# A change to a kernel

A Trainium2 kernel in raw Bass. Each change is traced through the code before it is run; then its result is given, and at the end why.

## The inputs

From the reference program:

~~~python
kernel_name = 'mk_hybrid_d1_jaxref_r8_f8b460'
~~~

The reference program's inputs, by name, type and shape:

~~~text
L0_attn_a_x: float32 [4, 1024, 128]
L0_attn_a_Wqkv: float32 [128, 384]
L0_attn_a_bqkv: float32 [384]
L0_attn_a_Wout: float32 [128, 128]
L0_attn_a_bout: float32 [128]
L0_attn_b_W_qkv: float32 [128, 384]
L0_attn_b_b_qkv: float32 [384]
L0_attn_b_W_out: float32 [128, 128]
L0_attn_b_b_out: float32 [128]
L0_ffn_w_gate: int32 [384, 128]
L0_ffn_w_up: int32 [384, 128]
L0_ffn_w_down: int32 [128, 384]
~~~

## The kernel

This version passes the check below. Parts that the changes do not touch are left out, as marked.

~~~python
from contextlib import ExitStack
import concourse.bass as bass
from concourse import mybir
from concourse.alu_op_type import AluOpType as ALU
ACT = mybir.ActivationFunctionType
F32 = mybir.dt.float32
BF16 = mybir.dt.bfloat16
F32R = mybir.dt.float32r
I32 = mybir.dt.int32
AX_X = mybir.AxisListType.X
P = 128
B, S, E, H = 4, 1024, 128, 16
HD = E // H
HIDDEN = 384
FB = HIDDEN // P
EPS = 1e-5
DEQUANT = 1.0 / 127.0
# ... lines 18 to 20 left out
TILES = B * S // P
CHUNK = 512
TPC = CHUNK // P
CHUNKS = B * S // CHUNK
KB = S // P
HG = 4
GROUPS = H // HG
WINDOWS = B * GROUPS
PARTS = 2
PD = PARTS * HD
TILE_ROWS = 64
PAIRS = HG // 2
GUARD_ROW = 2 * PD
SHIFT_PARTS = 2
SHIFT_ROW = TILE_ROWS - SHIFT_PARTS
JOB_ROWS = SHIFT_ROW
SCORE_ROWS = TILE_ROWS
VH = HD + 1
VW = KB * HG * VH
VPAD = 32 - VH
BUFS = 3
RING = 3
PROBS = 6
# ... lines 44 to 50 stand in the diff
        for f in range(2):
            for j in ([0, 3, 2, 1] if causal and f == 0 else range(KB)):
                c0 = max(0, j * P - f * CHUNK) if causal else 0
                if c0 < CHUNK:
# ... lines 55 to 67 left out
        cut = len(stream) if cut is None else cut
# ... lines 69 to 85 left out
        for i, (dw, s) in enumerate(self.turn_steps):
            if (dw, s) == (0, self.half_end[0] + 2):
                self.turn_ends[i].append((0, "norm", 0))
            if (dw, s) == (1, 1):
                self.turn_ends[i].append((0, "norm", 1))
            for jw, x in (y for slot in self.turn_jobs[i] for y in slot):
                if self.ends_half(x):
# ... lines 93 to 99 stand in the diff
                start = k + 4 + lead if x[0] == 0 else start
            if k in due:
                events.append(due.pop(k))
            elif start is not None and k >= start and (k - start) % 3 == 0 and units:
                events.append(units.pop(0))
        self.before = events + units + list(due.values())
        self.project_at = project_at
# ... lines 107 to 113 stand in the diff
        self.jobs_before, self.jobs_turn = cut, len(jobs)
        self.jobs_all = WINDOWS * len(stream)
        assert self.units_turn % 2 == 0
# ... lines 117 to 129 stand in the diff
        def sb(name, shape, dt):
            return ctx.enter_context(nc.sbuf_tensor(name, shape, dt))
        def sem(name):
            return ctx.enter_context(nc.semaphore(name))
        psum = ctx.enter_context(nc.psum_tensor("psum", [P, 8, CHUNK], F32))
        x = sb("x", [P, TILES, E], F32)
        first_stats = sb("first_stats", [P, TILES, 6], F32)
        first_moments = sb("first_moments", [P, 6, TILES], F32)
# ... lines 138 to 140 left out
        xn = sb("xn", [P, 2, TPC, E], F32)
# ... lines 142 to 148 left out
        qop = sb("qop", [P, BUFS, 2, PAIRS, CHUNK], F32)
        kop = sb("kop", [P, BUFS, PAIRS, S], F32)
        probs = sb("probs", [P, PROBS, 2, CHUNK], F32)
        junk = sb("junk", [P, RING, CHUNK], BF16)
# ... lines 153 to 158 stand in the diff
        att_raw = sb("att_raw", [P, 2, TPC, HG, VH], F32)
        rden = sb("rden", [P, 2, TPC, HG], F32)
        att = sb("att", [P, WINDOWS, KB, HG * HD], F32)
        ot = sb("ot", [P, TPC, E], F32)
# ... lines 163 to 166 left out
        bias_row = sb("bias_row", [1, 2, 4, E], F32)
        bqk = sb("bqk", [P, 2, 2], F32)
        bvo = sb("bvo", [P, 2, 2, E], F32)
        early = probs[:].rearrange("p u h q -> p (u h q)")
        wsize = 3 * FB * P
        wint = early[:, 0:wsize].bitcast(I32).rearrange("p (k c d) -> p k c d", k=3, c=FB)
        wflt = early[:, wsize:2 * wsize].rearrange("p (k c d) -> p k c d", k=3, c=FB)
        wqkv_raw = early[:, 2 * wsize:2 * wsize + 6 * E].rearrange("p (l n) -> p l n", l=2)
        bias_raw = early[0:1, 2 * wsize + 6 * E:2 * wsize + 12 * E].rearrange("p (l n) -> p l n", l=2)
        wffn = sb("wffn", [P, 3, FB, P], F32)
        ident = sb("ident", [P, P], F32)
        ident_bf = sb("ident_bf", [P, P], BF16)
        ones = sb("ones", [1, P], F32)
# ... lines 180 to 187 stand in the diff
        v_set = sem("v_set")
        operands_zeroed = sem("operands_zeroed")
        ones_ready = sem("ones_ready")
        wqkv_ready = sem("wqkv_ready")
        wflt_ready = sem("wflt_ready")
        setup_psum = sem("setup_psum")
        setup_ready = sem("setup_ready")
        moment_steps = [sem(f"moment_steps{k}") for k in range(3)]
        var_ready = [sem(f"var_ready{k}") for k in range(3)]
        rstd_ready = [sem(f"rstd_ready{k}") for k in range(3)]
        xn_ready = [sem(f"xn_ready{k}") for k in range(2)]
        xt_psum = [sem(f"xt_psum{k}") for k in range(2)]
        xt_ready = [sem(f"xt_ready{k}") for k in range(2)]
        qkv_psum = sem("qkv_psum")
        qk_ready = sem("qk_ready")
        part1_ready = sem("part1_ready")
        part2_ready = sem("part2_ready")
# ... lines 205 to 210 stand in the diff
        ring_free = sem("ring_free")
        begun = sem("begun")
        negmax_ready = sem("negmax_ready")
# ... lines 214 to 233 left out
        def wait(eng, s, value):
            if isinstance(value, int) and value <= 0:
                return
            eng.wait_ge(s, value)
# ... lines 238 to 240 left out
        def pipeline(eng, body, first=0):
            for n in range(first, CHUNKS):
                body(n, n % 2, n)
        def stages(layer, m):
            return m + 2 < CHUNKS, 0 <= m + 1 < CHUNKS, m >= 0, m >= 0 and layer == 0
        block = ctx.enter_context(nc.Block())
        @block.sync
# ... lines 248 to 261 stand in the diff
            for l, w in enumerate((wout_a, wout_b)):
                sp.dma_start(wout[:, l, :], w).then_inc(other_weights_loaded, SEM_DMA)
            def store_parts(layer, i, half):
                n = layer * CHUNKS + i * 2 + half
                cols, sequence = slice(half * CHUNK, (half + 1) * CHUNK), bass.ds(i, 1)
                q_dst = q_parts.rearrange("(b g) h (i d) t -> b i (g h) d t", g=GROUPS, d=HD)
                k_dst = k_parts.rearrange("(b g) h (i d) t -> b i (g h) d t", g=GROUPS, d=HD)
                for k, ready in enumerate((part1_ready, part2_ready)):
                    sp.wait_ge(ready, n + 1)
                    sp.dma_start(q_dst[sequence, k, :, :, cols].rearrange("o h d t -> (o h) d t"),
# ... lines 272 to 304 stand in the diff
                    for i in range(2):
                        row, half = TILE_ROWS * i + SHIFT_ROW, SHIFT_PARTS * PAIRS * TPC
                        dst = qop[row:row + SHIFT_PARTS, buf, f]
                        sp.dma_start(dst, shift_rows[half * i:half * (i + 1), f, :]).then_inc(shift_loaded[f], SEM_DMA)
# ... lines 309 to 320 stand in the diff
                        for dw, kind, f in end:
                            if kind == "shift":
                                shift_to_operand(f, (buf + dw) % BUFS, w * plan.units_turn + unit)
# ... lines 324 to 328 left out
            for c in range(CHUNKS):
                sp.wait_ge(x_new, CHUNKS + c + 1)
                sp.dma_start(out_tiles[:, c * TPC:(c + 1) * TPC, :], x[:, c * TPC:(c + 1) * TPC, :]).then_inc(stored, SEM_DMA)
# ... lines 332 to 337 stand in the diff
            nc.gpsimd.memset(key_mask[:], 0.0).then_inc(zeroed, 1)
# ... lines 339 to 344 stand in the diff
            nc.gpsimd.affine_select(out=mask[:, CHUNK - P:], in_=mask[:, CHUNK - P:], compare_op=ALU.is_ge, fill=MASKED, base=0,
                                    pattern=[[-1, P]], channel_multiplier=1).then_inc(zeroed, 1)
            pool.wait_ge(zeroed, 7)
            for i in range(2):
                rows = slice(TILE_ROWS * i, TILE_ROWS * (i + 1))
                nc.gpsimd.affine_select(out=key_mask[rows], in_=key_mask[rows], compare_op=ALU.is_ge, fill=MASKED, base=0,
                                        pattern=[[TILE_ROWS, 2], [-1, P]], channel_multiplier=1).then_inc(zeroed, 1)
                pool.wait_ge(zeroed, 8 + 2 * i)
                nc.gpsimd.affine_select(out=half_ident[rows], in_=half_ident[rows], compare_op=ALU.not_equal, fill=1.0, base=0,
                                        pattern=[[-1, TILE_ROWS]], channel_multiplier=1).then_inc(zeroed, 1)
                pool.wait_ge(zeroed, 9 + 2 * i)
            nc.gpsimd.tensor_copy(ident_bf[:], ident[:]).then_inc(consts_ready, 1)
            def inverse_deviation(k, mo, count):
# ... lines 358 to 376 stand in the diff
                    pool.wait_ge(negmax_ready, half + 1)
                    whole = negmax[:, f, :].rearrange("p (r i t) -> p i r t", r=PAIRS, i=2)
                    nothing = zeros[:].rearrange("p (r i t) -> p i r t", r=PAIRS, i=2)
                    nc.gpsimd.tensor_tensor(shift[:, f, :, 0], whole, nothing, ALU.add).then_inc(shift_begun, 1)
                    pool.wait_ge(shift_begun, half + 1)
# ... lines 382 to 387 stand in the diff
                pool.wait_ge(xn_ready[0], (layer + 1) * CHUNKS)
                nc.gpsimd.tensor_tensor(x[:], x[:], bvo[:, layer, 1:2, :].broadcast_to([P, TILES, E]), ALU.add).then_inc(x_biased, 1)
                def turn(w, buf, ends, copy):
# ... lines 391 to 402 left out
                def middle(n, buf, m):
                    out_stage, _, _, qkv_stage = stages(layer, m)
# ... lines 405 to 407 left out
                    if out_stage:
                        inverse_deviation(1, moments[:, 2], g + 3)
                pipeline(pool, middle, -1)
# ... lines 411 to 423 stand in the diff
                nc.scalar.copy(xt[:, buf, :], psum[:, bank, :]).then_inc(xt_ready[0], 1)
            def take_qk(layer, g, buf, banks):
                for t in range(2):
                    act.wait_ge(qkv_psum, 3 * g + t + 1)
                    if t == 0:
                        wait(act, part2_ready, g - 1)
                    nc.scalar.activation(qk[:, buf, t, :], psum[:, banks + t, :], ACT.Identity,
                                         bias=bqk[:, layer, t:t + 1]).then_inc(qk_ready, 1)
                act.wait_ge(qk_ready, 2 * (g + 1))
# ... lines 433 to 443 stand in the diff
                half_base = layer * 2 * WINDOWS
                def exp_unit(w, wmod, s, pair, unit, static_unit):
                    f, j, c0 = plan.steps[s]
# ... lines 447 to 449 left out
                    if pair == 0:
                        before = w * plan.n + s + 1 - PROBS // 2
                        if not (isinstance(before, int) and before <= 0):
                            act.wait_ge(sums_done, sums_base + before)
# ... lines 454 to 494 left out
                def turn(w, buf, steps, ends, unit, static_unit, between=None):
                    for i, ((dw, s), end) in enumerate(zip(steps, ends)):
# ... lines 497 to 503 left out
                        for jw, kind, f in end:
                            copy_unit(w + jw, kind, f, unit, static_unit)
                            unit, static_unit = unit + 1, static_unit + 1
# ... lines 507 to 523 stand in the diff
                last, last_buf = WINDOWS - 1, (WINDOWS - 1) % BUFS
                unit += last * plan.units_turn
                unit, _ = turn(last, last_buf, plan.turn_steps[:plan.n - plan.turn], plan.last_ends, unit, unit, early_chunk)
                copy_sums(last, 1)
                copy_unit(last, "norm", 1, unit, unit)
                def silu(g, buf, c):
                    act.wait_ge(gate_up_psum, 2 * FB * g + 2 * c + 1)
                    if c == 0:
                        wait(act, down_psum, g)
                    nc.scalar.activation(hid[:, c, :], psum[:, 2 + 2 * (c % 2), :], ACT.Silu).then_inc(silu_ready, 1)
                def middle(n, buf, m):
                    out_stage, ffn_stage, _, qkv_stage = stages(layer, m)
# ... lines 536 to 549 left out
                    if out_stage:
                        copy_ffn_xt(n + 2, 0)
                pipeline(act, middle, -1)
# ... lines 553 to 562 stand in the diff
                nc.vector.tensor_tensor(mo[:, 3], s[:, 1], s[:, 4], ALU.subtract)
                nc.vector.tensor_tensor(mo[:, 4], s[:, 2], s[:, 5], ALU.add).then_inc(moment_steps[k], 1)
                dve.wait_ge(moment_steps[k], 3 * count + 2)
                nc.vector.tensor_scalar(mo[:, 0], mo[:, 2], 0.5, None, ALU.mult)
                nc.vector.tensor_scalar(mo[:, 4], mo[:, 4], 1.0 / E, EPS, ALU.mult, ALU.add)
                nc.vector.scalar_tensor_tensor(out=mo[:, 3], in0=mo[:, 3], scalar=0.25, in1=mo[:, 3],
                                               op0=ALU.mult, op1=ALU.mult).then_inc(moment_steps[k], 1)
                dve.wait_ge(moment_steps[k], 3 * count + 3)
                nc.vector.tensor_tensor(mo[:, 5], mo[:, 3], mo[:, 4], ALU.add).then_inc(var_ready[k], 1)
            def normalise(k, n, mo, column, out, before):
                wait(dve, xt_psum[k], before)
                for t in range(TPC):
                    ins = nc.vector.tensor_scalar(out[:, t, :], x[:, bass.ds(n * TPC + t, 1), :].rearrange("p o e -> p (o e)"),
                                                  mo[:, 0, bass.ds(column + t, 1)], mo[:, 1, bass.ds(column + t, 1)],
                                                  ALU.subtract, ALU.mult)
                ins.then_inc(xn_ready[k], 1)
# ... lines 579 to 582 left out
            def split_chunk(layer, n, buf, v_bank):
                g = layer * CHUNKS + n
                dve.wait_ge(qkv_psum, 3 * (g + 1))
                bv = bvo[:, layer, 0, :].rearrange("p (g c d) -> p g c d", g=GROUPS, d=HD)
                vb = v[:, bass.ds((n - buf) * (GROUPS * VW // 2), GROUPS * VW)].rearrange("p (g k c d) -> p g k c d", g=GROUPS, k=KB, d=VH)
                for t in range(TPC):
                    src = psum[:, v_bank, t * P:(t + 1) * P].rearrange("p (g c d) -> p g c d", g=GROUPS, d=HD)
                    ins = nc.vector.tensor_tensor(vb[:, :, TPC * buf + t, :, 0:HD], src, bv, ALU.add)
                ins.then_inc(v_ready, 1)
                dve.wait_ge(part1_ready, g + 1)
                wait(dve, parts_stored[buf], (g - buf) * (STORES // 2))
                nc.vector.tensor_tensor(parts[:, buf, 1], qk[:, buf], parts[:, buf, 0], ALU.subtract).then_inc(part2_ready, 1)
            def order_columns(l):
# ... lines 596 to 628 stand in the diff
                half_base = layer * 2 * WINDOWS
                def run_job(job, index, static_index):
                    f, c, qb, kh, width, diagonal = job
                    slot = static_index % RING
                    src, dst = psum[:, 4 + slot, 0:width], maxima[:, f, c, qb, kh:kh + 1]
                    dve.wait_ge(ring_full, index + 1)
                    if diagonal:
                        dve.sem_inc(begun, 1)
                        nc.vector.tensor_tensor_reduce(out=junk[:, slot, 0:width], in0=src, in1=mask[:, CHUNK - width:], scale=1.0,
                                                       scalar=LOWEST, op0=ALU.add, op1=ALU.max, accum_out=dst).then_inc(ring_free, 1)
                    else:
                        nc.vector.tensor_reduce(dst, src, AX_X, ALU.max).then_inc(ring_free, 1)
# ... lines 641 to 670 left out
                def turn(w, buf, jobs, ends, index, static_index, unit, between=None):
# ... lines 672 to 698 left out
                    for f, u in norms:
                        invert_denominators(w, f, u)
                        scales.append(f)
                    for f in scales:
                        scale_sums(w, f)
# ... lines 704 to 712 stand in the diff
                        negate_max(due, index - 1)
                    due = job[0] if plan.ends_half(job) else None
                if due is not None:
# ... lines 716 to 721 left out
                _, unit = turn(last, last % BUFS, plan.last_jobs, plan.last_ends, index, index, last * plan.units_turn + unit, early_chunk)
                invert_denominators(last, 1, unit)
                scale_sums(last, 1)
                def middle(n, buf, m):
# ... lines 726 to 750 left out
                    if qkv_stage:
                        if m == 0:
                            dve.wait_ge(vwin_ready, WINDOWS)
                        split_chunk(1, n, buf, 1)
                pipeline(dve, middle, -1)
        @block.tensor
# ... lines 757 to 770 stand in the diff
                return ins
            def transpose_xn(g, buf, bank):
                pe.wait_ge(xn_ready[0], g + 1)
                transpose_tiles(xn[:, buf], bank).then_inc(xt_psum[0], 1)
            def qkv_products(layer, g, buf, qk_banks, v_bank):
                pe.wait_ge(xt_ready[0], g + 1)
                for t in range(2):
                    mm(psum[:, qk_banks + t, :], wqkv[:, layer, t, :], xt[:, buf, :], start=True, stop=True).then_inc(qkv_psum, 1)
                for t in range(TPC):
                    ins = mm(psum[:, v_bank, t * P:(t + 1) * P], xt[:, buf, t * P:(t + 1) * P], wqkv[:, layer, 2, :],
# ... lines 781 to 802 stand in the diff
                half_base = layer * 2 * WINDOWS
                def run_job(lap, buf, job, index, static_index):
                    f, c, qb, kh, width, _ = job
                    slot = 4 + static_index % RING
                    wait(pe, ring_free, index - RING + 1)
# ... lines 808 to 813 stand in the diff
                def scores(w, buf, s, pair, unit, static_unit):
                    f, j, c0 = plan.steps[s]
                    bank = 2 * (static_unit % 2)
                    if s == plan.half_start[f] and pair == 0:
                        pe.wait_ge(shift_loaded[f], (layer * WINDOWS + w + 1) * 2 * SEM_DMA)
                    wait(pe, probs_ready, unit - 1)
                    diagonal = plan.causal and j * P >= f * CHUNK
                    for h in range(2):
                        rows = slice(TILE_ROWS * h, TILE_ROWS * h + SCORE_ROWS)
                        ins = mm(psum[:, bank + h, c0:], kop[rows, buf, pair, j * P:(j + 1) * P].bitcast(F32R),
# ... lines 824 to 880 left out
                def turn(w, buf, lap, steps, jobs, ends, index, static_index, unit, static_unit, between=None):
                    prev = (0, plan.turn - 1, unit - 2)
                    for i, ((dw, s), slots, end) in enumerate(zip(steps, jobs, ends)):
                        for part in range(4):
                            for jw, job in slots[part]:
                                run_job(lap + (buf + jw) // BUFS, (buf + jw) % BUFS, job, index, static_index)
                                index, static_index = index + 1, static_index + 1
# ... lines 888 to 898 left out
                    return index, unit, prev
                index, unit = job_base, unit_base
                for kind, *what in plan.before:
# ... lines 902 to 913 stand in the diff
                        s, pair = what
                        scores(0, 0, s, pair, unit, unit)
                        if s and pair:
# ... lines 917 to 922 left out
                index, unit = index + last * plan.jobs_turn, unit + last * plan.units_turn
                index, unit, prev = turn(last, last_buf, last // BUFS, plan.turn_steps[:plan.n - plan.turn], plan.last_jobs, plan.last_ends,
# ... lines 925 to 975 left out
def kernel(**inputs):
# ... lines 977 to 981 left out
    for name in _INS:
        a = np.ascontiguousarray(inputs[name])
        arrays[f"in_{name}"] = a
        args.append(nc.dram_tensor(f"in_{name}", a.shape, mybir.dt.from_np(a.dtype), kind="ExternalInput").ap())
# ... lines 986 to 989 left out
~~~

## The check

Each version is built for the chip and then run in the instruction-level simulator with its race detector on. The run must end, and the outputs must be finite and agree with the reference within bounds. A version can fail by a data race, a semaphore race, a deadlock, NaN or inf, wrong values, a read of memory that it has not written, or a refusal by the build. The simulator fills memory that was never written with NaN and refuses most reads of bytes that still belong to an earlier tile.

## Change 1, to the kernel above

~~~diff
--- before.py
+++ after.py
@@ -44,7 +44,7 @@
 SLOT_WEIGHTS = (1, 1, 1, 0)
 SEM_DMA = 16
 class Plan:
-    def __init__(self, causal, turn, cut, idle_steps, lead, project_at):
+    def __init__(self, causal, turn, cut, idle_steps, lead, project_at, chunk_jobs):
         self.causal = causal
         self.turn = turn
         self.steps = []
@@ -93,7 +93,13 @@
                     self.turn_ends[i + 1].append((jw, "shift", x[0]))
         units = [("exp", s, pair) for s in range(turn) for pair in range(2)]
         events, due, start = [], {}, None
+        chunk_at = {4 + chunk_jobs * i: ("chunk", 2 + i) for i in range(CHUNKS - 2)} if chunk_jobs else {}
+        weights_at = 4 + chunk_jobs * (CHUNKS - 2)
         for k, x in enumerate(stream[:cut]):
+            if k in chunk_at:
+                events.append(chunk_at[k])
+            if chunk_jobs and k == weights_at:
+                events.append(("weights",))
             events.append(("job", x))
             if self.ends_half(x):
                 due[k + 4] = ("shift", x[0])
@@ -107,7 +113,7 @@
         own = [i for i, (dw, _) in enumerate(self.turn_steps) if dw == 0]
         self.last_jobs = [[[x for x in slot if x[0] == 0] for slot in self.turn_jobs[i]] for i in own]
         self.last_ends = [[x for x in self.turn_ends[i] if x[0] == 0] for i in own]
-        self.units_before = sum(kind != "job" for kind, *_ in self.before)
+        self.units_before = sum(kind in ("shift", "exp") for kind, *_ in self.before)
         self.units_turn = 2 * n + sum(map(len, self.turn_ends))
         self.units_all = (self.units_before + (WINDOWS - 1) * self.units_turn + 2 * len(own)
                           + sum(map(len, self.last_ends)) + 1)
@@ -117,13 +123,14 @@
     def ends_half(self, job):
         f, c, qb, kh, _, _ = job
         return (c, qb, kh) == (HG - 1, TPC - 1, 0 if self.causal and f == 0 else 1)
-PLANS = [Plan(causal=False, turn=3, cut=32 + 22, idle_steps=0, lead=7, project_at=(6, 8, 11)), Plan(causal=True, turn=2, cut=None, idle_steps=1, lead=12, project_at=(2, 4, 8))]
+PLANS = [Plan(causal=False, turn=3, cut=32 + 22, idle_steps=0, lead=7, project_at=(6, 8, 11), chunk_jobs=5), Plan(causal=True, turn=2, cut=None, idle_steps=1, lead=12, project_at=(2, 4, 8), chunk_jobs=0)]
 def transformer_pair_kernel(nc, x_in, wqkv_a, bqkv_a, wout_a, bout_a, wqkv_b, bqkv_b, wout_b, bout_b,
                             w_gate, w_up, w_down, out):
     x_tiles = x_in.rearrange("b (t p) e -> p (b t) e", p=P)
     out_tiles = out.rearrange("b (t p) e -> p (b t) e", p=P)
     STORES = 2 * PARTS * SEM_DMA
-    LOADS = 2 * 7 * SEM_DMA
+    LOADS = 2 * 5 * SEM_DMA
+    LATE_LOADS = 2 * 2 * SEM_DMA
     q_parts = nc.dram_tensor("q_parts", [WINDOWS, HG, PD, S], F32, kind="Internal").ap()
     k_parts = nc.dram_tensor("k_parts", [WINDOWS, HG, PD, S], F32, kind="Internal").ap()
     with ExitStack() as ctx:
@@ -153,6 +160,7 @@
         maxima = sb("maxima", [P, 2, HG, TPC, 2], F32)
         negmax = sb("negmax", [P, 2, HG * TPC], F32)
         zeros = sb("zeros", [P, HG * TPC], F32)
+        one = sb("one", [P, 1], F32)
         shift = sb("shift", [P, 2, 2, SHIFT_PARTS, PAIRS, TPC], BF16)
         shift_rows = sb("shift_rows", [SHIFT_PARTS * HG * TPC, 2, P], F32)
         sums = sb("sums", [P, 2, CHUNK], F32)
@@ -180,8 +188,8 @@
         mask = sb("mask", [P, CHUNK], F32)
         key_mask = sb("key_mask", [P, 2, P], BF16)
         half_ident = sb("half_ident", [P, TILE_ROWS], BF16)
-        x_loaded = [sem(f"x_loaded{k}") for k in range(3)]
-        qkv_weights_loaded = sem("qkv_weights_loaded")
+        x_loaded = [sem(f"x_loaded{k}") for k in range(CHUNKS)]
+        qkv_weights_loaded = [sem(f"qkv_weights_loaded{l}") for l in range(2)]
         other_weights_loaded = sem("other_weights_loaded")
         zeroed = sem("zeroed")
         consts_ready = sem("consts_ready")
@@ -205,6 +213,7 @@
         v_ready = sem("v_ready")
         parts_stored = [sem(f"parts_stored{p}") for p in range(2)]
         operands_loaded = [sem(f"operands_loaded{p}") for p in range(BUFS)]
+        late_operands_loaded = [sem(f"late_operands_loaded{p}") for p in range(BUFS)]
         vwin_ready = sem("vwin_ready")
         x_biased = sem("x_biased")
         ring_full = sem("ring_full")
@@ -248,14 +257,15 @@
         def _(sp):
             def load_x(c, loaded):
                 sp.dma_start(x[:, c * TPC:(c + 1) * TPC, :], x_tiles[:, c * TPC:(c + 1) * TPC, :]).then_inc(loaded, SEM_DMA)
+            def load_qkv_weights(l, w, b, bo):
+                sp.dma_start(wqkv_raw[:, l, :], w).then_inc(qkv_weights_loaded[l], SEM_DMA)
+                sp.dma_start(bias_raw[0:1, l, :], b.rearrange("(o n) -> o n", o=1)).then_inc(qkv_weights_loaded[l], SEM_DMA)
+                sp.dma_start(bias_row[0:1, l, 3, :], bo.rearrange("(o n) -> o n", o=1)).then_inc(qkv_weights_loaded[l], SEM_DMA)
             load_x(0, x_loaded[0])
-            for l, (w, b, bo) in enumerate(((wqkv_a, bqkv_a, bout_a), (wqkv_b, bqkv_b, bout_b))):
-                sp.dma_start(wqkv_raw[:, l, :], w).then_inc(qkv_weights_loaded, SEM_DMA)
-                sp.dma_start(bias_raw[0:1, l, :], b.rearrange("(o n) -> o n", o=1)).then_inc(qkv_weights_loaded, SEM_DMA)
-                sp.dma_start(bias_row[0:1, l, 3, :], bo.rearrange("(o n) -> o n", o=1)).then_inc(qkv_weights_loaded, SEM_DMA)
-            load_x(1, x_loaded[1])
-            for c in range(2, CHUNKS):
-                load_x(c, x_loaded[2])
+            load_qkv_weights(0, wqkv_a, bqkv_a, bout_a)
+            for c in range(1, CHUNKS):
+                load_x(c, x_loaded[c])
+            load_qkv_weights(1, wqkv_b, bqkv_b, bout_b)
             for k, w in enumerate((w_gate, w_up)):
                 sp.dma_start(wint[:, k], w.rearrange("(c p) d -> p c d", p=P)).then_inc(other_weights_loaded, SEM_DMA)
             sp.dma_start(wint[:, 2], w_down.rearrange("d (c p) -> d c p", p=P)).then_inc(other_weights_loaded, SEM_DMA)
@@ -272,33 +282,32 @@
                                  parts[:, half, k, 0, :]).then_inc(parts_stored[half], SEM_DMA)
                     sp.dma_start(k_dst[sequence, k, :, :, cols].rearrange("o h d t -> (o h) d t"),
                                  parts[:, half, k, 1, :]).then_inc(parts_stored[half], SEM_DMA)
-            def load_operands(w, buf):
+            def load_operands(layer, w, buf):
                 q_heads = q_parts[bass.ds(w, 1)].rearrange("o (r i) d t -> i d (o r) t", i=2)
                 k_heads = k_parts[bass.ds(w, 1)].rearrange("o (r i) d t -> i d (o r) t", i=2)
+                def load_queries(i, f, loaded):
+                    for row in (TILE_ROWS * i, TILE_ROWS * i + PD):
+                        sp.dma_start(qop[row:row + PD, buf, f], q_heads[i, :, :, f * CHUNK:(f + 1) * CHUNK]).then_inc(loaded, SEM_DMA)
+                for p in range(2):
+                    sp.wait_ge(parts_stored[p], (layer * B + w // GROUPS + 1) * STORES)
                 for i in range(2):
                     base = TILE_ROWS * i
-                    for f in range(2):
-                        for row in (base, base + PD):
-                            sp.dma_start(qop[row:row + PD, buf, f],
-                                         q_heads[i, :, :, f * CHUNK:(f + 1) * CHUNK]).then_inc(operands_loaded[buf], SEM_DMA)
+                    load_queries(i, 0, operands_loaded[buf])
                     for row, part in ((base, slice(0, PD)), (base + PD, slice(HD, PD)), (base + PD + HD, slice(0, HD))):
                         sp.dma_start(kop[row:row + part.stop - part.start, buf], k_heads[i, part]).then_inc(operands_loaded[buf], SEM_DMA)
+                for i in range(2):
+                    load_queries(i, 1, late_operands_loaded[buf])
             for layer, plan in enumerate(PLANS):
-                for i in range(B // 2):
+                for half in range(2):
+                    store_parts(layer, 0, half)
+                if layer == 0:
+                    load_operands(layer, 0, 0)
+                for i in range(1, B):
                     for half in range(2):
                         store_parts(layer, i, half)
-                for p in range(2):
-                    sp.wait_ge(parts_stored[p], (layer * B + B // 2) * STORES)
-                if layer == 0:
-                    sp.wait_ge(ones_ready, 2)
-                    sp.wait_ge(operands_zeroed, 2)
-                load_operands(0, 0)
-                for i in range(B // 2, B):
-                    for half in range(2):
-                        store_parts(layer, i, half)
-                for p in range(2):
-                    sp.wait_ge(parts_stored[p], (layer + 1) * B * STORES)
-                load_operands(1, 1)
+                    if layer == 1 and i == 1:
+                        load_operands(layer, 0, 0)
+                load_operands(layer, 1, 1)
                 unit = unit_base = layer * PLANS[0].units_all
                 def shift_to_operand(f, buf, unit):
                     sp.wait_ge(probs_ready, unit + 1)
@@ -309,12 +318,12 @@
                 for kind, *what in plan.before:
                     if kind == "shift":
                         shift_to_operand(what[0], 0, unit)
-                    if kind != "job":
+                    if kind in ("shift", "exp"):
                         unit += 1
                 def turn(w, buf, ends, load):
                     if load:
                         sp.wait_ge(sums_done, layer * WINDOWS * PLANS[0].n + w * plan.n + 1)
-                        load_operands(w + 2, (buf + 2) % BUFS)
+                        load_operands(layer, w + 2, (buf + 2) % BUFS)
                     unit = unit_base + plan.units_before
                     for end in ends:
                         unit += 2
@@ -332,6 +341,7 @@
             sp.wait_ge(stored, CHUNKS * SEM_DMA)
         @block.gpsimd
         def _(pool):
+            nc.gpsimd.memset(one[:], 1.0)
             nc.gpsimd.memset(zeros[:], 0.0).then_inc(zeroed, 1)
             nc.gpsimd.memset(ident[:], 0.0).then_inc(zeroed, 1)
             nc.gpsimd.memset(mask[:], 0.0).then_inc(zeroed, 1)
@@ -339,6 +349,7 @@
             nc.gpsimd.memset(half_ident[:], 0.0).then_inc(zeroed, 1)
             nc.gpsimd.memset(ones[:], 1.0)
             nc.gpsimd.memset(power[:], -0.5)
+            nc.gpsimd.memset(v[:, 0:GROUPS * VW], 1.0).then_inc(v_set, 1)
             pool.wait_ge(zeroed, 5)
             nc.gpsimd.affine_select(out=ident[:], in_=ident[:], compare_op=ALU.not_equal, fill=1.0, base=0,
                                     pattern=[[-1, P]], channel_multiplier=1).then_inc(zeroed, 1)
@@ -358,19 +369,16 @@
                 pool.wait_ge(var_ready[k], count)
                 nc.gpsimd.tensor_tensor(mo[:, 1], mo[:, 5], power[:, 0:mo.shape[-1]], ALU.pow).then_inc(rstd_ready[k], 1)
             inverse_deviation(2, first_moments[:, :, 0:TPC], 1)
-            nc.gpsimd.memset(v[:], 1.0).then_inc(v_set, 1)
             inverse_deviation(2, first_moments[:, :, TPC:2 * TPC], 2)
-            pool.wait_ge(rstd_ready[2], 2)
-            for i in range(2):
-                row = TILE_ROWS * i + GUARD_ROW
-                nc.gpsimd.memset(kop[row:row + SCORE_ROWS - GUARD_ROW], 1.0).then_inc(ones_ready, 1)
-                pool.wait_ge(ones_ready, i + 1)
+            pool.wait_ge(xn_ready[0], 2)
+            nc.gpsimd.memset(v[:, GROUPS * VW:], 1.0).then_inc(v_set, 1)
             inverse_deviation(2, first_moments[:, :, 2 * TPC:], 3)
             for layer, plan in enumerate(PLANS):
-                pool.wait_ge(v_ready, (layer + 1) * CHUNKS)
                 sums_base = layer * WINDOWS * PLANS[0].n
                 half_base = layer * 2 * WINDOWS
                 def copy_v(w, buf):
+                    chunks = min(2 * (w // GROUPS) + 2 + (w % GROUPS == GROUPS - 1), CHUNKS)
+                    pool.wait_ge(v_ready, layer * CHUNKS + chunks)
                     nc.gpsimd.tensor_copy(vwin[:, buf, :], v[:, bass.ds(w * VW, VW + VPAD)]).then_inc(vwin_ready, 1)
                 def split_shift(w, f):
                     half = half_base + 2 * w + f
@@ -382,6 +390,14 @@
                     nc.gpsimd.tensor_tensor(shift[:, f, :, 1], whole, shift[:, f, :, 0], ALU.subtract).then_inc(shift_ready, 1)
                 copy_v(0, 0)
                 copy_v(1, 1)
+                if layer == 0:
+                    pool.wait_ge(vwin_ready, 2)
+                    pool.wait_ge(xn_ready[0], CHUNKS)
+                    for u in range(1, BUFS):
+                        for i in range(2):
+                            row = TILE_ROWS * i + GUARD_ROW
+                            nc.gpsimd.memset(kop[row:row + SCORE_ROWS - GUARD_ROW, u], 1.0).then_inc(ones_ready, 1)
+                            pool.wait_ge(ones_ready, 2 * u + i - 1)
                 for kind, *what in plan.before:
                     if kind == "shift":
                         split_shift(0, what[0])
@@ -411,13 +427,20 @@
         @block.scalar
         def _(act):
             act.wait_ge(zeroed, 1)
-            for i in range(2):
-                rows = slice(TILE_ROWS * i + GUARD_ROW, TILE_ROWS * i + SCORE_ROWS)
-                nc.scalar.copy(qop[rows].rearrange("p u f r t -> p (u f r t)").bitcast(F32R),
-                               zeros[rows, 0:1].broadcast_to([SCORE_ROWS - GUARD_ROW, BUFS * PAIRS * S])).then_inc(operands_zeroed, 1)
-            act.wait_ge(setup_psum, 1)
-            nc.scalar.copy(bqk[:].rearrange("p l t -> p (l t)"), psum[:, 6, 0:4])
-            nc.scalar.copy(bvo[:].rearrange("p l t e -> p (l t e)"), psum[:, 7, :]).then_inc(setup_ready, 1)
+            def fill_rows(tile, u, source):
+                for i in range(2):
+                    rows = slice(TILE_ROWS * i + GUARD_ROW, TILE_ROWS * i + SCORE_ROWS)
+                    dst = tile[rows, u].bitcast(F32R)
+                    nc.scalar.copy(dst, source[rows].broadcast_to([SCORE_ROWS - GUARD_ROW, PAIRS * S])).then_inc(operands_zeroed, 1)
+            qop_rows = qop[:].rearrange("p u f r t -> p u (f r t)")
+            kop_rows = kop[:].rearrange("p u r t -> p u (r t)")
+            fill_rows(qop_rows, 0, zeros[:, 0:1])
+            fill_rows(kop_rows, 0, one[:])
+            def take_biases(l, qk_bank, vo_bank, column):
+                act.wait_ge(setup_psum, l + 1)
+                nc.scalar.copy(bqk[:, l, :], psum[:, qk_bank, 0:2])
+                nc.scalar.copy(bvo[:, l].rearrange("p t e -> p (t e)"), psum[:, vo_bank, column:column + 2 * E]).then_inc(setup_ready, 1)
+            take_biases(0, 6, 7, 0)
             def copy_xt(g, buf, bank):
                 act.wait_ge(xt_psum[0], g + 1)
                 wait(act, qkv_psum, 3 * (g - 1))
@@ -433,11 +456,17 @@
                 wait(act, parts_stored[buf], (g - buf) * (STORES // 2))
                 nc.scalar.copy(parts[:, buf, 0].bitcast(F32R), qk[:, buf]).then_inc(part1_ready, 1)
             copy_xt(0, 0, 0)
-            def first_chunk(n, buf, m):
-                if m + 1 < CHUNKS:
-                    copy_xt(n + 1, 1 - buf, 1 - buf)
-                take_qk(0, n, buf, 2 + 3 * buf)
-            pipeline(act, first_chunk)
+            copy_xt(1, 1, 1)
+            take_qk(0, 0, 0, 2)
+            take_qk(0, 1, 1, 5)
+            take_biases(1, 0, 0, 2 * E)
+            copy_xt(2, 0, 0)
+            def chunk(n):
+                if n + 1 < CHUNKS:
+                    copy_xt(n + 1, (n + 1) % 2, (n + 1) % 2)
+                take_qk(0, n, n % 2, 2)
+                if 2 <= n < BUFS + 1:
+                    fill_rows(qop_rows, n - 1, zeros[:, 0:1])
             for layer, plan in enumerate(PLANS):
                 unit_base = layer * PLANS[0].units_all
                 sums_base = layer * WINDOWS * PLANS[0].n
@@ -507,17 +536,19 @@
                         if between:
                             between(i)
                     return unit, static_unit
-                if layer == 0:
-                    for k in range(3):
-                        act.wait_ge(setup_psum, 2 + k)
-                        nc.scalar.copy(wffn[:, k].rearrange("p c d -> p (c d)"), psum[:, k, 0:HIDDEN]).then_inc(setup_ready, 1)
                 unit = unit_base
                 for kind, *what in plan.before:
-                    if kind == "shift":
+                    if kind == "chunk":
+                        chunk(what[0])
+                    elif kind == "weights":
+                        for k in range(3):
+                            act.wait_ge(setup_psum, 3 + k)
+                            nc.scalar.copy(wffn[:, k].rearrange("p c d -> p (c d)"), psum[:, k, 0:HIDDEN]).then_inc(setup_ready, 1)
+                    elif kind == "shift":
                         copy_unit(0, "shift", what[0], unit, unit)
                     elif kind == "exp":
                         exp_unit(0, 0, what[0], what[1], unit, unit)
-                    if kind != "job":
+                    if kind in ("shift", "exp"):
                         unit += 1
                 windows(act, lambda w, buf, lap: turn(w, buf, plan.turn_steps, plan.turn_ends, w * plan.units_turn + unit,
                                                  buf * plan.units_turn + unit), WINDOWS - 1)
@@ -553,10 +584,14 @@
         @block.vector
         def _(dve):
             dve.sem_inc(att_ready, 2)
-            def row_moments(k, st, mo, first_tile, tiles, count):
+            def row_stats(st, first_tile, tiles):
                 for t in range(tiles):
                     ins = nc.vector.bn_stats(st[:, t, :], x[:, bass.ds(first_tile + t, 1), :].rearrange("p o e -> p (o e)"))
-                ins.then_inc(moment_steps[k], 1)
+                return ins
+            def row_moments(k, st, mo, first_tile, tiles, count):
+                row_stats(st, first_tile, tiles).then_inc(moment_steps[k], 1)
+                moments_of(k, st, mo, count)
+            def moments_of(k, st, mo, count):
                 s = st.rearrange("p t s -> p s t")
                 dve.wait_ge(moment_steps[k], 3 * count + 1)
                 nc.vector.tensor_tensor(mo[:, 2], s[:, 1], s[:, 4], ALU.add)
@@ -596,33 +631,45 @@
                 for dst, src in ((wqkv[:, l], wqkv_raw[:, l]), (bias_row[0:1, l, 0:3], bias_raw[:, l])):
                     ins = nc.vector.tensor_copy(dst.rearrange("p t (h d) -> p t h d", d=HD),
                                                 src.rearrange("p (h t d) -> p t h d", t=3, d=HD))
-                ins.then_inc(wqkv_ready, 1)
-            def first_row_moments(n, chunks, count):
+                ins.then_inc(wqkv_ready, 2)
+            def first_row_stats(n, chunks):
+                for c in range(n, n + chunks):
+                    dve.wait_ge(x_loaded[c], SEM_DMA)
+                    ins = row_stats(first_stats[:, c * TPC:(c + 1) * TPC], c * TPC, TPC)
+                return ins
+            def first_moments_of(n, chunks, count):
                 tiles = slice(n * TPC, (n + chunks) * TPC)
-                row_moments(2, first_stats[:, tiles], first_moments[:, :, tiles], n * TPC, chunks * TPC, count)
-            dve.wait_ge(x_loaded[0], SEM_DMA)
-            first_row_moments(0, 1, 0)
-            dve.wait_ge(qkv_weights_loaded, 6 * SEM_DMA)
+                moments_of(2, first_stats[:, tiles], first_moments[:, :, tiles], count)
+            def first_normalise(n):
+                normalise(0, n, first_moments, n * TPC, xn[:, n % 2], n - 1)
+            first_row_stats(0, 1).then_inc(moment_steps[2], 1)
+            first_moments_of(0, 1, 0)
+            dve.wait_ge(qkv_weights_loaded[0], 3 * SEM_DMA)
             order_columns(0)
             dve.wait_ge(rstd_ready[2], 1)
-            normalise(0, 0, first_moments, 0, xn[:, 0], 0)
-            order_columns(1)
-            dve.wait_ge(x_loaded[1], SEM_DMA)
-            first_row_moments(1, 1, 1)
+            first_normalise(0)
+            first_row_stats(1, 1).then_inc(moment_steps[2], 1)
+            first_moments_of(1, 1, 1)
+            first_row_stats(2, 2)
             dve.wait_ge(rstd_ready[2], 2)
-            normalise(0, 1, first_moments, TPC, xn[:, 1], 0)
-            dve.wait_ge(x_loaded[2], (CHUNKS - 2) * SEM_DMA)
-            first_row_moments(2, CHUNKS - 2, 2)
-            dve.wait_ge(rstd_ready[2], 3)
+            first_normalise(1)
+            first_row_stats(4, 2)
             dve.wait_ge(setup_ready, 1)
             dve.wait_ge(v_set, 1)
-            def first_chunk(n, buf, m):
-                if m + 2 < CHUNKS:
-                    normalise(0, n + 2, first_moments, (n + 2) * TPC, xn[:, buf], n + 1)
-                split_chunk(0, n, buf, 4 + 3 * buf)
-            pipeline(dve, first_chunk)
-            dve.wait_ge(other_weights_loaded, 5 * SEM_DMA)
-            nc.vector.tensor_scalar(wflt, wint, DEQUANT, None, ALU.mult).then_inc(wflt_ready, 1)
+            split_chunk(0, 0, 0, 4)
+            first_row_stats(6, 2).then_inc(moment_steps[2], 1)
+            first_moments_of(2, CHUNKS - 2, 2)
+            split_chunk(0, 1, 1, 7)
+            dve.wait_ge(qkv_weights_loaded[1], 3 * SEM_DMA)
+            order_columns(1)
+            dve.wait_ge(rstd_ready[2], 3)
+            first_normalise(2)
+            dve.wait_ge(v_set, 2)
+            def chunk(n):
+                if n + 1 < CHUNKS:
+                    first_normalise(n + 1)
+                if n > 2:
+                    split_chunk(0, n - 1, (n - 1) % 2, 7)
             for layer, plan in enumerate(PLANS):
                 job_base = layer * PLANS[0].jobs_all
                 unit_base = layer * PLANS[0].units_all
@@ -704,9 +751,16 @@
                     return index, unit
                 index = job_base
                 due = None
-                for kind, job, *_ in plan.before:
+                for kind, *what in plan.before:
+                    if kind == "chunk":
+                        chunk(what[0])
+                    elif kind == "weights":
+                        chunk(CHUNKS)
+                        dve.wait_ge(other_weights_loaded, 5 * SEM_DMA)
+                        nc.vector.tensor_scalar(wflt, wint, DEQUANT, None, ALU.mult).then_inc(wflt_ready, 1)
                     if kind != "job":
                         continue
+                    job = what[0]
                     run_job(job, index, index)
                     index += 1
                     if due is not None:
@@ -757,14 +811,13 @@
         def _(pe):
             mm = nc.tensor.matmul
             pe.wait_ge(consts_ready, 1)
-            pe.wait_ge(wqkv_ready, 2)
-            for l in range(2):
+            def spread_biases(l, qk_bank, vo_bank, column):
+                pe.wait_ge(wqkv_ready, 2 * l + 2)
                 for t in range(2):
-                    mm(psum[:, 6, 2 * l + t:2 * l + t + 1], bias_row[0:1, l, t, :], ones[0:1, 0:1], start=True, stop=True)
-            for l in range(2):
-                mm(psum[:, 7, 2 * l * E:2 * l * E + E], ones[0:1, :], bias_row[0:1, l, 2, :], start=True, stop=True)
-                ins = mm(psum[:, 7, 2 * l * E + E:2 * l * E + 2 * E], ones[0:1, :], bias_row[0:1, l, 3, :], start=True, stop=True)
-            ins.then_inc(setup_psum, 1)
+                    mm(psum[:, qk_bank, t:t + 1], bias_row[0:1, l, t, :], ones[0:1, 0:1], start=True, stop=True)
+                mm(psum[:, vo_bank, column:column + E], ones[0:1, :], bias_row[0:1, l, 2, :], start=True, stop=True)
+                mm(psum[:, vo_bank, column + E:column + 2 * E], ones[0:1, :], bias_row[0:1, l, 3, :], start=True, stop=True).then_inc(setup_psum, 1)
+            spread_biases(0, 6, 7, 0)
             def transpose_tiles(src, bank):
                 for t in range(TPC):
                     ins = nc.tensor.transpose(psum[:, bank, t * P:(t + 1) * P], src[:, t, :], ident[:])
@@ -781,22 +834,28 @@
                              start=True, stop=True)
                 ins.then_inc(qkv_psum, 1)
             transpose_xn(0, 0, 0)
-            def first_chunk(n, buf, m):
-                if m + 1 < CHUNKS:
-                    wait(pe, xt_ready[0], n)
-                    transpose_xn(n + 1, 1 - buf, 1 - buf)
-                wait(pe, qk_ready, 2 * (n - 1))
-                wait(pe, v_ready, n - 1)
-                qkv_products(0, n, buf, 2 + 3 * buf, 4 + 3 * buf)
+            transpose_xn(1, 1, 1)
             pe.wait_ge(setup_ready, 1)
-            pipeline(pe, first_chunk)
+            qkv_products(0, 0, 0, 2, 4)
+            qkv_products(0, 1, 1, 5, 7)
+            spread_biases(1, 0, 0, 2 * E)
+            pe.wait_ge(setup_ready, 2)
+            transpose_xn(2, 0, 0)
+            def chunk(n):
+                if n + 1 < CHUNKS:
+                    pe.wait_ge(xt_ready[0], n)
+                    transpose_xn(n + 1, (n + 1) % 2, (n + 1) % 2)
+                pe.wait_ge(qk_ready, 2 * n)
+                pe.wait_ge(v_ready, n)
+                qkv_products(0, n, n % 2, 2, 7)
             def transpose_weights(k):
                 for c in range(FB):
                     ins = nc.tensor.transpose(psum[:, k, c * P:(c + 1) * P], wflt[:, k, c, :], ident[:])
                 ins.then_inc(setup_psum, 1)
             for layer, plan in enumerate(PLANS):
-                pe.wait_ge(qk_ready, 2 * (layer + 1) * CHUNKS)
-                pe.wait_ge(v_ready, (layer + 1) * CHUNKS)
+                if layer == 1:
+                    pe.wait_ge(qk_ready, 2 * (layer + 1) * CHUNKS)
+                    pe.wait_ge(v_ready, (layer + 1) * CHUNKS)
                 job_base = layer * PLANS[0].jobs_all
                 unit_base = layer * PLANS[0].units_all
                 sums_base = layer * WINDOWS * PLANS[0].n
@@ -808,6 +867,12 @@
                     if (f, c, qb, kh) == (0, 0, 0, 0):
                         earlier = layer * len(range(buf, WINDOWS, BUFS))
                         pe.wait_ge(operands_loaded[buf], (lap + earlier + 1) * LOADS)
+                        if layer == 0 and lap == 0:
+                            pe.wait_ge(operands_zeroed, 4 + 2 * buf)
+                            wait(pe, ones_ready, 2 * buf)
+                    if (f, c, qb, kh) == (1, 0, 0, 0):
+                        earlier = layer * len(range(buf, WINDOWS, BUFS))
+                        pe.wait_ge(late_operands_loaded[buf], (lap + earlier + 1) * LATE_LOADS)
                     rows, r = slice(TILE_ROWS * (c % 2), TILE_ROWS * (c % 2) + JOB_ROWS), c // 2
                     mm(psum[:, slot, 0:width], qop[rows, buf, f, r, qb * P:(qb + 1) * P].bitcast(F32R),
                        kop[rows, buf, r, kh * CHUNK:kh * CHUNK + width].bitcast(F32R), start=True, stop=True).then_inc(ring_full, 1)
@@ -902,12 +967,20 @@
                     if kind == "job":
                         run_job(0, 0, what[0], index, index)
                         index += 1
-                        if layer == 0 and index in (4, 8, 12):
-                            pe.wait_ge(wflt_ready, 1)
-                            transpose_weights(index // 4 - 1)
+                        continue
+                    if kind == "chunk":
+                        chunk(what[0])
+                        continue
+                    if kind == "weights":
+                        pe.wait_ge(wflt_ready, 1)
+                        pe.wait_ge(xt_ready[0], CHUNKS)
+                        pe.wait_ge(qk_ready, 2 * CHUNKS)
+                        for k in range(3):
+                            transpose_weights(k)
                         continue
                     if layer == 0 and unit == 0:
-                        pe.wait_ge(setup_ready, 4)
+                        pe.wait_ge(setup_ready, 5)
+                        pe.wait_ge(v_ready, CHUNKS)
                     if kind == "shift":
                         transpose_unit(0, "shift", what[0], unit, unit)
                     else:
~~~

### Trace

1. Hunks in order.
- Plan: `chunk_jobs`, new events ("chunk", 2..7) and ("weights",); `units_before` counts only shift and exp.
- LOADS 224 to 160, LATE_LOADS 64; new tile `one`; more semaphores (`x_loaded` x8, `qkv_weights_loaded` x2, `late_operands_loaded` x3).
- SP: load order, `load_operands` with its own `parts_stored` waits, queries of half 1 on the late semaphore.
- Pool: v memset split, waits in `copy_v`, kop guard memset only for u=1,2.
- ACT: `fill_rows`, `take_biases`, chunks moved into `plan.before`.
- DVE: stats split from moments, split chunks delayed one event, `wqkv_ready` by 2.
- PE: biases per layer (banks 6,7, then bank 0), chunks on banks 2,3,7, new operand waits.

2. Plan, layer 0. `chunk_at` is k=4,9,14,19,24,29 for chunks 2..7, and weights come at 34; cut is 54. A half has HG*TPC*2 = 32 jobs, so half 0 ends at k=31 and the shift is due at k=35. At 34 the weights event precedes its job. Thus no shift or exp unit precedes the weights. SP, ACT and PE all count units by shift/exp only, as does `units_before`.

3. Counts of loads. Per window: i=0,1 times (2 query DMAs + 3 key DMAs) = 10, times 16 = 160 = 2*5*16. Late: 2*2 = 4 DMAs, 64. PE waits for both on the first job of each half, per lap. Closed.

4. Can the `parts_stored` wait be met by the wrong stores? One batch gives 4 DMAs of 16 per half = 64 = STORES. In layer 0 the first wait is 64 with only i=0 issued. In layer 1 the wait is 320 while i=1 stores (to 384) are already issued. The `if layer == 1 and i == 1` stands level with `for half`. A chunk 10 store needs part1_ready 11, and ACT writes that part only after `wait(act, parts_stored[buf], (g - buf) * (STORES // 2))` = 10*32 = 320. DVE does the same for part 2. So 320 was reached by the i=0 stores alone before any i=1 store was issued. Later windows work the same: w=4 asks 128, implied by the issue of i=2; w=12 asks 256, the total. The Trainium skill's warning on two DMAs sharing one semaphore is met by that gate.

5. Wait-for order at the start. DVE: stats 0, order_columns(0), normalise 0, normalise 1 (rstd 2 from Pool before its xn_ready 2 wait). `moment_steps[2]`: 3 per group; the third group waits 7, reached by the increment after stats 6,7. PE: biases 0, transposes 0 and 1, products 0 and 1, then `wqkv_ready` 4, which DVE gives after split 1, which needs only products 1 and ACT's part 1. Then `setup_ready` 2 before transpose 2 into bank 0. No cycle. `wqkv_ready` is 2 per layer against waits 2 and 4.

6. Bank 0 for layer 1 biases: columns 0..1 and 256..511. Transpose 0 was in bank 0; products 0 waited `xt_ready` 1. ACT reads the biases, then setup_ready 2 releases it. Banks 6 and 7 of layer 0 biases are released by `setup_ready` 1 before products 1. The ACT read of bqk after its own write is ordered through PE's setup_ready and qkv_psum.

7. Chunks by hand. n=2: PE transposes 3 into bank 1 (`xt_ready` 2, xn_ready 4 from DVE chunk 2), then `qk_ready` 4 and `v_ready` 2, products in 2,3,7. n=3: v_ready 3 needs DVE split 2, which DVE runs in its own chunk 3 after normalise 4 (xt_psum 3, given already). Split 2 needs part1_ready 3 from ACT chunk 2. n=7: no further transpose; split 6 in DVE chunk 7, split 7 in `chunk(CHUNKS)` under weights. All eight splits occur once, and nothing waits forward.

8. Does job 0 into bank 4 collide with split 0 or take_qk(1), now that the layer 0 waits on qk_ready and v_ready are gone? Job 0 waits `operands_loaded[0]` 160; those loads wait 64 on both stores, which wait part1_ready and part2_ready of chunks 0 and 1. Part 2 follows the v reads on DVE, and part 1 follows the qk reads on ACT; the Trainium skill has both queues strict FIFO. Banks 4, 5, 6 are free. Bank 7 belongs to chunks, not to the ring 4..6.

9. Weights: PE waits `wflt_ready`, `xt_ready` 8 and `qk_ready` 16 before banks 0..2. setup_psum goes 3,4,5 and ACT waits 3+k; setup_ready reaches 5, waited with v_ready 8 before unit 0. The probs alias is therefore read out before exps.

10. Guard rows. `fill_rows` makes [32, 2048] outputs: f r t = 2*2*512, r t = 2*1024. operands_zeroed: 4 for slot 0, 6 at n=2, 8 at n=3; PE waits 4+2*buf. ones_ready 2 and 4 for u=1,2 against 2*buf; Pool's own waits 1..4 match. `one` is set before the zeros memset whose increment ACT awaits. DMA rows 0..31 and 64..95 are disjoint from 32..63 and 96..127, so the loads do not need the dropped SP waits, and PE now waits for the guard rows itself. Shift DMAs to rows 62,63 follow later ACT work.

11. v and vwin. Chunks 0,1 write [0, GROUPS*VW), set by the first memset; DVE waits v_set 2 before chunk 2. `copy_v(3)` reads VPAD columns of the next batch, written by chunk 2: its count is 2+1 = 3. w=15: min gives 8. In layer 1 v_ready 10 replaces 16; vwin slots 0 and 1 were last read by windows 15 and 13, and Pool's middle with `inverse_deviation` for late chunks depends on their outputs. `min` and `==` need w as a Python int; the body of `windows` is left out, though `pipeline` is a plain range.

12. Weighing: no fault found. The riskiest access is the layer 1 operand load after i=1 stores, closed by the `parts_stored` wait of ACT and DVE; next is job 0 in bank 4, closed by `operands_loaded[0]`. Residual doubt lies in the left-out `windows`. The forecast is a pass.

Verdict before the run: it passes the check (chance of passing: 77 in 100).

### Result

The version passed the check. It also gave the right result on a Trainium2 chip.

## Why change 1 passed

A near version failed with a data race:

~~~text
RaceCondition: Serialization hazard (Pool instruction with Q7 core 2 writing SBUF partitions 32-47 then Pool instruction with Q7 core 0 writing SBUF partitions 32-47): the earlier instruction is Pool instruction #27 and engine Pool is only synchronized with Pool instructions through #25 when the current instruction issues; two Q7 cores both reading, or both writing, the same 16 SBUF partitions at the same time can corrupt data and hang the Pool engine (seen on trn2 hardware). Make the Pool engine wait for the earlier instruction's completion before it issues the current one.
Earlier instruction:
[cut]
~~~

From that version to this one:

~~~diff
--- before.py
+++ after.py
@@ -392,4 +392,5 @@
                 copy_v(1, 1)
                 if layer == 0:
+                    pool.wait_ge(vwin_ready, 2)
                     pool.wait_ge(xn_ready[0], CHUNKS)
                     for u in range(1, BUFS):
@@ -397,4 +398,5 @@
                             row = TILE_ROWS * i + GUARD_ROW
                             nc.gpsimd.memset(kop[row:row + SCORE_ROWS - GUARD_ROW, u], 1.0).then_inc(ones_ready, 1)
+                            pool.wait_ge(ones_ready, 2 * u + i - 1)
                 for kind, *what in plan.before:
                     if kind == "shift":
~~~

The riskiest spot is the kop guard memset, now placed straight after `copy_v(0, 0)` and `copy_v(1, 1)`. Those copies start at partition 0, so core 2 writes partitions 32-47. The memset of `kop[row:row + SCORE_ROWS - GUARD_ROW, u]` starts at row 32, so core 0 writes 32-47. The rule comes from the message: two Q7 cores must not write the same 16 partitions unless Pool has waited for the earlier instruction. The Trainium skill's GPSIMD page agrees that consecutive Pool instructions are no barrier between cores.

`pool.wait_ge(vwin_ready, 2)` supplies that wait. `xn_ready[0]` cannot, since DVE raises it and no line shown makes DVE wait for these copies first. The near version lacks the line, and its message fits: core 2 then core 0, with Pool synchronized only through #25. Instruction #27 is likely `copy_v(1, 1)`; the pair's details are cut.

The second differing line, `pool.wait_ge(ones_ready, 2 * u + i - 1)`, asks 1, 2, 3, 4. Its last trip also orders the row 96 memset (core 0 on 96-111) before `split_shift`, which starts at 0 and uses core 6 there. Dropping that line alone is not run. The old code had `pool.wait_ge(rstd_ready[2], 2)` before its memsets and the same kind of wait after each.

The trace in hindsight. The forecast was right, but the real risk was not closed. Step 10 recounted the `ones_ready` waits ("Pool's own waits 1..4 match") without asking which Q7 core writes partitions 32-63 and 96-127, and `pool.wait_ge(vwin_ready, 2)` was never examined. The riskiest access named in step 12, the layer 1 operand load, is not the one the near run shows.

Recounts agree: loads 160 and 64, first layer 1 store wait 320, job halves of 32, `operands_zeroed` 4, 6, 8, `copy_v(3)` count 3.

Step 11 rested on left-out lines for the layer 1 reuse of vwin. Its doubt whether `w` works with `min` and `==` is settled, since the version built and ran.

To carry over. When a Pool instruction on a partition slice starting above 0 is moved next to Pool instructions that start at 0, work out which Q7 core, counted from each operand's start, touches each group of 16 partitions, and find a Pool wait on the earlier one's completion on both sides.
